# A change to a kernel

A Trainium2 kernel in raw Bass. Each change is traced through the code before it is run; then its result is given, and at the end why.

## The inputs

From the reference program:

~~~python
kernel_name = 'mk_gnn_preln_d4_gnn_r32_550aa0'
~~~

The reference program's inputs, by name, type and shape:

~~~text
x: float32 [3125, 16]
src: int32 [100000]
dst: int32 [100000]
edge_attr_16: float32 [100000, 16]
edge_weight: float32 [100000]
L0_gnn_W1: float32 [64, 32]
L0_gnn_b1: float32 [64]
L0_gnn_W2: float32 [16, 64]
L0_gnn_b2: float32 [16]
L2_gnn_W_gcn: float32 [48, 16]
L2_gnn_W1: float32 [32, 48]
L2_gnn_b1: float32 [32]
L2_gnn_W2: float32 [16, 32]
L2_gnn_b2: float32 [16]
L3_gnn_W1: float32 [16, 128]
L3_gnn_b1: float32 [128]
L3_gnn_W2: float32 [128, 256]
L3_gnn_b2: float32 [256]
L3_gnn_root: float32 [16, 16]
~~~

## The kernel

This version passes the check below. Parts that the changes do not touch are left out, as marked.

~~~python
from contextlib import ExitStack
import concourse.bass as bass
from concourse import mybir
ALU = mybir.AluOpType
ACT = mybir.ActivationFunctionType
AX_X = mybir.AxisListType.X
F32 = mybir.dt.float32
F16 = mybir.dt.float16
BF16 = mybir.dt.bfloat16
I32 = mybir.dt.int32
N = 3125
C = 16
E = 100000
EP = 125
TILES = E // EP
CT = 16
CHUNKS = TILES // CT
PAIRS = CHUNKS // 2
# ... lines 19 to 21 left out
LO = NP * G // H
# ... lines 23 to 25 left out
R0 = 20
OG = 4
HALF = CT // 2
DC = 8
DU = 4
BT = 160
BLOCKS = TILES // BT
BP = BT // (2 * CT)
PT = {1: 4, 2: 10, 3: 3}
UNITS = {n: [(o, min(4, PT[n] - o)) for o in range(0, PT[n], 4)] for n in PT}
# ... lines 36 to 38 left out
SG = 2
# ... lines 40 to 43 left out
EPS = 1e-5
class Chain:
    def __init__(self, engine, sem, base=0):
        self.engine, self.sem, self.base, self.n = engine, sem, base, 0
# ... lines 48 to 56 stand in the diff
    H2 = b1_2.shape[0]
    PC = wg_t.shape[1]
    H3 = b1_3.shape[0]
    OO = C * C
    table0 = nc.dram_tensor("table0", (NP * G, R0), F32, kind="Internal").ap()
# ... lines 62 to 64 left out
    starts = nc.dram_tensor("starts", (E + NP * G, R0), F32, kind="Internal").ap()
# ... lines 66 to 68 left out
    with ExitStack() as ctx:
# ... lines 70 to 76 left out
        iota_lo = sb("iota_lo", [EP, LO], F16)
# ... lines 78 to 81 left out
        b2r_0 = sb("b2r_0", [EP, 2, C])
# ... lines 83 to 92 left out
        ew = sb("ew", [EP, TILES])
# ... lines 94 to 103 left out
        wide = sb("wide", [EP, TILES, C])
# ... lines 105 to 130 left out
        rd = sb("rd", [EP, TILES])
# ... lines 132 to 153 left out
        gat = sb("gat", [EP, 2, CT, 2 * R0])
        lstage = sb("lstage", [EP, 2, 2, CT])
# ... lines 156 to 158 left out
        ab = sb("ab", [EP, CT, 2, C])
        prod = sb("prod", [EP, CT, 7, C])
        dots = sb("dots", [EP, CT, 7])
        inv = sb("inv", [EP, CT, 2])
        co = sb("co", [EP, CT, 2])
        cx = sb("cx", [EP, CT, 2])
        ga = sb("ga", [EP, CT, 2])
        m = sb("m", [EP, CT, 2, C])
        mt = sb("mt", [EP, CT, 2, C])
        part_h = sb("part_h", [EP, 2, 2, C, CT], F16)
        part_b = sb("part_b", [EP, 3, C, CT], BF16)
        packed = sb("packed", [EP, 2, CT, 2, C])
        rs = sb("rs", [EP, 2, CT])
# ... lines 172 to 174 left out
        pr = sb("pr", [EP, 2, C, C])
# ... lines 176 to 184 left out
        p_ab = [p_c, p_d]
        p_w = [p_c, p_d, p_e, p_acc]
# ... lines 187 to 221 left out
        L = range(4)
# ... lines 223 to 226 left out
        s_oh = [sem(f"s_oh{n}") for n in L]
        s_ohfree = [sem(f"s_ohfree{n}") for n in L]
# ... lines 229 to 233 left out
        s_mlp = {n: sem(f"s_mlp{n}") for n in (0, 3)}
        s_mfree = {n: sem(f"s_mfree{n}") for n in (0, 3)}
# ... lines 236 to 239 left out
        s_low = [sem(f"s_low{n}") for n in range(2)]
# ... lines 241 to 265 left out
        def onehot_row(ring, g, d, k):
            return onehot[:, g % 2, d, k, :] if ring == 2 else onehot[:, g // 2 % 2, g % 2, k, :]
# ... lines 268 to 290 left out
        def unit_masked(n, u, s):
            o, tiles = UNITS[n][u]
# ... lines 293 to 306 left out
        def _(sp):
# ... lines 308 to 314 left out
            sp.dma_start(starts[0:E, :].rearrange("(p a b) f -> p a (b f)", p=EP, b=BZ),
                         zero_rows.unsqueeze(1).to_broadcast((EP, TILES // BZ, BZ * R0))).then_inc(s_fill, 16)
            sp.dma_start(ew[:, :], edge_weight.rearrange("(p t) -> p t", p=EP)).then_inc(s_w, 16)
# ... lines 318 to 322 left out
            for d in range(2):
                sp.dma_start(b1c_0[d * H0:(d + 1) * H0, :], b1_0.rearrange("(k a) -> k a", a=1)).then_inc(s_w, 16)
                sp.dma_start(w2_0[d * H0:(d + 1) * H0, d * C:(d + 1) * C], w2_0t).then_inc(s_w, 16)
                sp.dma_start(b2r_0[:, d, :], b2_0.rearrange("(a c) -> a c", a=1).to_broadcast((EP, C))).then_inc(s_w, 16)
# ... lines 327 to 330 left out
            sp.dma_start(b2r_2[:, :], b2_2.rearrange("(a c) -> a c", a=1).to_broadcast((NP, C))).then_inc(s_w, 16)
# ... lines 332 to 342 left out
            def load_attributes(i):
                for s in range(2):
                    sp.wait_ge(s_xt[3], 2 * i + s + 1)
                    sp.dma_start(ea[:, s, :, :].rearrange("p t c -> p (t c)"),
                                 ea_rows[:, bass.ds(i * (2 * CT * C) + s * CT * C, CT * C)]).then_inc(s_ea[s], 16)
            def any_order():
                for n, (table, rows) in enumerate((
# ... lines 350 to 352 left out
                    sp.dma_start(rows_of(table), rows).then_inc(s_tab, 16)
                with sp.Fori(0, PAIRS) as i:
                    load_attributes(i)
            def sorted_order():
                starts_rows = starts[0:E, :].rearrange("(p t) f -> p (t f)", p=EP)
                running_rows = running.rearrange("(p t) c -> p (t c)", p=EP)
                def load_starts(n):
                    sp.wait_ge(s_put, 16 * G * (n + 1))
                    for b in range(BLOCKS):
# ... lines 362 to 364 left out
                        sp.dma_start(zb[0:EP, use % 2, :, :].rearrange("p t f -> p (t f)"),
                                     starts_rows[:, b * BT * R0:(b + 1) * BT * R0]).then_inc(s_z[use % 2], 16)
                def store_running(k, o):
                    sp.wait_ge(s_blk, o + (k * BLOCKS + 1))
                    sp.dma_start(running_rows[:, bass.ds(o * (BT * C), BT * C)],
                                 wide[:, bass.ds(o * BT, BT), :].rearrange("p t c -> p (t c)")).then_inc(s_sd, 16)
# ... lines 371 to 375 left out
                def load_digits(n, i, first=False):
                    for s in range(2):
                        if not first:
                            sp.wait_ge(s_masked[n], (2 * i + s) * UN[n] + (RING[n] - UN[n]))
                        at = bass.ds((i * (2 * CT) + (s * CT + CT - PT[n])) * EP, PT[n] * EP)
                        sp.dma_start(lob[n][:, s], digits_t.rearrange("d t e -> d (t e)")[:, at].unsqueeze(0)
                                     .to_broadcast((NP, 2, PT[n] * EP))).then_inc(s_lob[n][s], 16)
# ... lines 383 to 432 left out
        def _(pool):
            pool.memset(identity[:, :], 0.0).then_inc(s_const, 1)
            pool.wait_ge(s_const, 1)
            pool.affine_select(out=identity[:, :], in_=identity[:, :], compare_op=ALU.not_equal, fill=1.0,
                               base=0, pattern=[[-1, 128]], channel_multiplier=1).then_inc(s_const, 1)
            pool.iota(iota_lo_i, [[1, LO]], base=0, channel_multiplier=0).then_inc(s_const, 1)
            pool.iota(iota_kt_i.rearrange("p (k t) -> p k t", t=DC), [[1, NP], [0, DC]], base=0,
                      channel_multiplier=0).then_inc(s_const, 1)
            pool.iota(spare_i[:, :], [[NP, G]], base=E, channel_multiplier=1).then_inc(s_const, 1)
# ... lines 442 to 444 left out
            pool.affine_select(out=upper[:, :], in_=upper[:, :], compare_op=ALU.is_ge, fill=0.0,
                               base=0, pattern=[[1, NP]], channel_multiplier=-1).then_inc(s_const, 1)
            pool.iota(place_i[:, :], [[NP, B]], base=0, channel_multiplier=1).then_inc(s_const, 1)
            pool.wait_ge(s_in, 80)
            def gather_chunks(n, table, ends_of, row, tiles=CT):
                pool.wait_ge(s_tab, 16 * (n + 1))
                with pool.Fori(0, PAIRS) as i:
                    for s in range(2):
                        pool.wait_ge(s_gfree[n], 2 * i + s + 1)
                        pool.sem_inc(s_pool, 1)
                        pool.tensor_copy(istage[:, s, :, :], ends[:, :, bass.ds(i * (2 * CT) + s * CT, CT)]).then_inc(s_stage, 1)
                        pool.wait_ge(s_stage, 2 * i + s + 1 + n * CHUNKS)
# ... lines 457 to 467 left out
            def sorted_order():
                def put_rows(n, table):
# ... lines 470 to 474 left out
                    pool.indirect_dma_start(first_rows[:, 0:table.shape[1]], None, table,
                                            bass.IndirectOffsetOnAxis(ends[:, 1, 0:1], 0)).then_inc(s_first, 16)
                def get_last(k):
                    pool.wait_ge(s_sd, 16 * BLOCKS * (k + 1))
                    for g in range(G):
                        pool.indirect_dma_start(last_rows[:, g, :], None, running,
                                                bass.IndirectOffsetOnAxis(last_edge[:, g:g + 1], 0)).then_inc(s_last, 16)
# ... lines 482 to 499 left out
        def _(act):
# ... lines 501 to 514 left out
            def squares0(i2):
                act.wait_ge(s_ab, i2 + 1)
                nc.scalar.activation(prod[:, :, 0:2, :], ab[:, :, :, :], ACT.Square).then_inc(s_squares, 1)
# ... lines 518 to 524 left out
            def onehots_s(s, chunk):
                act.wait_ge(s_low[1], chunk + 1)
                act.wait_ge(s_ohfree[1], chunk * (CT // OG) + CT // OG)
# ... lines 528 to 557 left out
            def hidden2(step):
                for q in range(H):
                    act.wait_ge(s_node, step[("hidden", q)])
# ... lines 561 to 585 left out
            def sorted_order():
                def pack(i, s):
                    act.wait_ge(s_gat[0][s], (i + 1) * (CT * 16))
                    nc.scalar.activation(packed[:, s, :, 0, :], gat[:, s, :, 0:C], ACT.Copy)
                    nc.scalar.activation(rs[:, s, :], gat[:, s, :, C], ACT.Copy).then_inc(s_gfree[0], 1)
# ... lines 591 to 612 left out
                with act.Fori(0, PAIRS) as i:
                    for s in range(2):
                        act.wait_ge(s_gat[2][s], (i + 1) * ((CT - PT[2]) * 16))
                        nc.scalar.activation(wide[:, bass.ds(i * (2 * CT) + s * CT, CT - PT[2]), :],
                                             gat[:, s, 0:CT - PT[2], 0:C], ACT.Copy).then_inc(s_gfree[2], 1)
# ... lines 618 to 637 left out
        def _(dve):
            step = {}
# ... lines 640 to 678 left out
            with dve.Fori(0, TILES // DC // DU) as i:
                for s in range(DU):
                    dve.wait_ge(s_cnt_mm, DU * i + s + 1)
                    a, b = digits(s % 2)
                    at = bass.ds(i * (DU * DC) + s * DC, DC)
                    for d in range(2):
                        v.tensor_tensor(a[:, d], place[:, d, at].unsqueeze(1).to_broadcast((EP, NP, DC)),
                                        iota_kt[:, :, :], ALU.is_equal)
                        last = v.tensor_tensor(b[:, d], group[:, d, at].unsqueeze(1).to_broadcast((EP, G, DC)),
                                               iota_kt[:, 0:G, :], ALU.is_equal)
                    last.then_inc(s_cnt_oh, 1)
            roots = [0]
            def mask_high(d):
                v.tensor_tensor(hmask[d], t_f[:, d, :].unsqueeze(1).to_broadcast((EP, H, TILES)),
                                iota_lo[0:EP, 0:H].unsqueeze(2).to_broadcast((EP, H, TILES)), ALU.is_equal)
            def inverse_root(out_ap, in_ap):
# ... lines 695 to 698 left out
                c.link(v.reciprocal(stat[:, 3, :], stat[:, 2, :]))
# ... lines 700 to 702 left out
            def over_channels(ap):
                return ap.unsqueeze(2).to_broadcast((NP, G, C))
            def layernorm_relu():
                c.link(v.tensor_reduce(stat[:, 0, :], nx[:, :, :], AX_X, ALU.add))
                c.link(v.tensor_scalar(stat[:, 0, :], stat[:, 0, :], 1.0 / C, None, ALU.mult))
                c.link(v.tensor_tensor(na[:, :, :], nx[:, :, :], over_channels(stat[:, 0, :]), ALU.subtract))
                c.link(v.tensor_tensor(nb[:, :, :], na[:, :, :], na[:, :, :], ALU.mult))
                c.link(v.tensor_reduce(stat[:, 3, :], nb[:, :, :], AX_X, ALU.add))
# ... lines 711 to 714 left out
            def layer_sums(n, what):
                dve.wait_ge(s_done, n + 1)
                v.tensor_copy(accs[:, :], p_acc[0:NP, 0:LO]).then_inc(s_accs, 1)
                dve.wait_ge(s_node, step[what])
# ... lines 719 to 723 left out
            def onehots(n, chunk, s, g, og, ring, ends_of):
                dve.wait_ge(s_ohfree[n], chunk * (CT // og) + g + 1)
                for k in range(og):
                    for d in ends_of:
# ... lines 728 to 735 stand in the diff
                    last = v.tensor_scalar(lstage[:, s, d, :], lo[d][:, bass.ds(i * (2 * CT) + s * CT, CT)],
                                           0.0, None, ALU.add)
                return last
            def weigh(out2, part, i, s, d):
                mask = hmask[d][:, :, bass.ds(i * (2 * CT) + s * CT, CT)]
# ... lines 741 to 752 stand in the diff
            dve.sem_inc(s_deg, 1)
            c.link(v.tensor_tensor(rdeg[:, :], degs[:, 0, :], degs[:, 1, :], ALU.add))
            c.link(v.tensor_scalar(rdeg[:, :], rdeg[:, :], EPS, None, ALU.max))
# ... lines 756 to 772 left out
            def nodes2(scale):
# ... lines 774 to 776 left out
                for q in range(H):
                    dve.wait_ge(s_node, step[("turned", q)])
                    v.tensor_copy(feat[0:C, 0, :], p_xt[0:C, 0:LO]).then_inc(s_feat, 1)
                    dve.wait_ge(s_node, step[("features", q)])
                    v.tensor_copy(feat[0:PC, 1, :], p_a[0:PC, 0:LO]).then_inc(s_feat, 1)
                dve.wait_ge(s_node, step[("update", H - 1)])
                c.link(v.tensor_tensor(nb[:, :, :], p_c[0:NP, 0:G * C].rearrange("p (g c) -> p g c", g=G),
                                       b2r_2[:, :].unsqueeze(1).to_broadcast((NP, G, C)), ALU.add))
                c.link(v.tensor_tensor(na[:, :, :], nb[:, :, :], nh[:, :, :], ALU.add))
                c.link(v.tensor_tensor(nx[:, :, :], nx[:, :, :], na[:, :, :], ALU.add))
            def rows_3(more=lambda: None):
                layernorm_relu()
                dve.sem_inc(s_feat, 1)
                more()
                for q in range(H):
                    dve.wait_ge(s_node, step[("turned3", q)])
                    v.tensor_copy(feat[0:C, 0, :], p_xt[0:C, 0:LO]).then_inc(s_feat, 1)
                    dve.wait_ge(s_node, step[("rooted", q)])
                    both = p_a[0:NP, 0:B * 2 * C].rearrange("p (b r c) -> p b r c", b=B, r=2)
                    v.tensor_copy(rows3[:, q * B:(q + 1) * B, 1, :], both[:, :, 0, :])
                    v.tensor_copy(ncc[:, q * B:(q + 1) * B, :], both[:, :, 1, :]).then_inc(s_feat, 1)
                v.tensor_copy(rows3[:, :, 0, :], nh[:, :, :]).then_inc(s_rows, 1)
            def nodes3():
# ... lines 800 to 809 stand in the diff
                v.tensor_tensor(prod[:, :, 2, :], a, xs, ALU.mult)
# ... lines 811 to 851 stand in the diff
                link(v.tensor_tensor(pr[:, :, :, :], p_w[j % banks][0:EP, :].rearrange("p (u i o) -> p u i o", u=2, i=C),
                                     rows.unsqueeze(3).to_broadcast((EP, 2, C, C)), ALU.mult))
                dve.sem_inc(s_mfree[3], 1)
                link(v.tensor_reduce(m[:, :, 0, :].rearrange("p (u j) c -> p j u c", u=2)[:, j],
                                     pr[:, :, :, :].rearrange("p u i o -> p u o i"), AX_X, ALU.add))
            def any_order():
# ... lines 858 to 861 left out
                dve.sem_inc(s_ohfree[0], 2)
                dve.sem_inc(s_sfree[0], 2)
                dve.sem_inc(s_mfree[0], 2)
                STEPS0 = 17
                with dve.Fori(0, PAIRS) as i:
# ... lines 867 to 873 stand in the diff
                        dve.wait_ge(s_p1, 2 * i + s + 1)
                        c0.link(v.tensor_tensor(part_h[:, 1].rearrange("p d c t -> p t d c"), m[:, :, :, :],
                                                part_h[:, 0].rearrange("p d c t -> p t d c"), ALU.subtract))
                        dve.wait_ge(s_sfree[0], 2 * i + s + 1)
                        c0.link(stage_low(i, s, (0, 1)))
# ... lines 879 to 881 left out
                        c0.link(last)
                        dve.sem_inc(s_stat[0], 1)
                        build_onehots(0, 2 * i + s, s, 2, (0, 1))
                    assert c0.n == 2 * STEPS0, c0.n
# ... lines 886 to 890 left out
                dve.sem_inc(s_ohfree[1], 4)
                dve.sem_inc(s_sfree[1], 2)
                STEPS1 = 11
                with dve.Fori(0, PAIRS) as i:
# ... lines 895 to 902 stand in the diff
                            last = weigh(stat_m[:, s, q], part_b[:, q], i, s, 0)
                        c1.link(last)
                        dve.sem_inc(s_stat[1], 1)
                        build_onehots(1, 2 * i + s, s, 4, (0,))
                    assert c1.n == 2 * STEPS1, c1.n
# ... lines 908 to 912 left out
                c.link(v.scalar_tensor_tensor(rows2[:, :, 1, :], ncc[:, :, :], SCALE16, rows2[:, :, 0, :],
                                              ALU.mult, ALU.subtract))
                dve.sem_inc(s_rows, 1)
                dve.sem_inc(s_gfree[2], 2)
                dve.sem_inc(s_ohfree[2], 4)
                dve.sem_inc(s_sfree[2], 2)
                STEPS2 = 2
                with dve.Fori(0, PAIRS) as i:
                    c2 = Chain(dve, s_chain[2], i * (2 * STEPS2))
                    for s in range(2):
# ... lines 923 to 925 left out
                        halves = gat[:, s, :, 0:C].bitcast(F16)
# ... lines 927 to 931 left out
                        build_onehots(2, 2 * i + s, s, 4, (1,))
# ... lines 933 to 935 left out
                rows_3()
                dve.sem_inc(s_gfree[3], 2)
                dve.sem_inc(s_ohfree[3], 2)
# ... lines 939 to 970 stand in the diff
                nodes3()
            def sorted_order():
                dve.wait_ge(s_node, step["within"])
                c.link(v.tensor_copy(pos[:, 0, :], p_b[0:NP, G:2 * G]))
                c.link(v.tensor_tensor_scan(pos[:, 1, :], ones[0:NP, 0:G], pos[:, 0, :], 0.0, ALU.mult, ALU.add))
                c.link(v.tensor_tensor(pos[:, 1, :], pos[:, 1, :], pos[:, 0, :], ALU.subtract))
                c.link(v.tensor_tensor(pos[:, 0, :], p_b[0:NP, 0:G], pos[:, 1, :], ALU.add))
                c.link(v.tensor_tensor(pos[:, 1, :], pos[:, 0, :], degs[:, 1, :], ALU.subtract))
# ... lines 979 to 981 left out
                c.link(v.tensor_tensor(pos[:, 1, :], pos[:, 1, :], spare[:, :], ALU.subtract))
                c.link(v.tensor_tensor(pos[:, 1, :], pos[:, 1, :], has[:, :], ALU.mult))
                c.link(v.tensor_tensor(first_edge[:, :], pos[:, 1, :], spare[:, :], ALU.add))
                v.tensor_tensor(oh_place[:, :], dig_l[:, 0:1].to_broadcast((EP, NP)), iota_lo[0:EP, 0:NP], ALU.is_equal)
                c.link(v.tensor_tensor(oh_group[:, :], dig_l[:, 1:2].to_broadcast((EP, G)), iota_lo[0:EP, 0:G],
                                       ALU.is_equal))
# ... lines 988 to 994 left out
                v.tensor_scalar(fold_z[:, 0:C], iota_lo[0:NP, 0:C], row_c[:, 0:1], None, ALU.is_equal)
                c.link(v.tensor_scalar(fold[:, :], iota_lo[0:NP, 0:C], row_c[:, 0:1], None, ALU.is_equal))
                def split_table(rows):
                    by_lo = rows[:, :, :].rearrange("p (h b) c -> p b h c", b=B)
# ... lines 999 to 1002 left out
                    for b in range(B):
                        last = v.scalar_tensor_tensor(low[:, b], by_lo[:, b], SCALE16, high[:, b], ALU.mult, ALU.subtract)
# ... lines 1005 to 1014 left out
                def keep_high(n, s, chunk, u):
                    o, tiles = UNITS[n][u]
# ... lines 1017 to 1027 left out
                def spread_rows(n, channels):
                    for b in range(BLOCKS):
# ... lines 1030 to 1034 left out
                        at = slice(b * BT, (b + 1) * BT)
                        for f in range(channels):
# ... lines 1037 to 1039 left out
                            else:
                                to, start = rd[:, at], rd[:, before:before + 1]
                            last = v.tensor_tensor_scan(to, same[:, at], zb[0:EP, use % 2, :, f],
# ... lines 1043 to 1045 left out
                def scan_block(link, o):
                    at = bass.ds(o * BT, BT)
                    for f in range(C):
                        last = v.tensor_tensor_scan(wide[:, at, f], same[:, at], wide[:, at, f],
                                                    tail[:, f:f + 1], ALU.mult, ALU.add)
                    link(last)
                    link(v.tensor_scalar(tail[:, :], wide[:, bass.ds(o * BT + BT - 1, 1), :].rearrange("p a c -> p (a c)"),
                                         0.0, None, ALU.add))
                    dve.sem_inc(s_blk, 1)
                def carried_sums(k, what):
                    c.link(v.tensor_scalar(tail[:, :], tail[:, :], cont[:, 0:1], None, ALU.mult))
                    v.tensor_tensor(crhs[:, :, :], oh_group[:, :].unsqueeze(2).to_broadcast((EP, G, C)),
                                    tail[:, :].unsqueeze(1).to_broadcast((EP, G, C)), ALU.mult).then_inc(s_crhs, 1)
                    dve.wait_ge(s_last, 16 * G * (k + 1))
                    c.link(v.tensor_tensor(na[:, :, :], last_rows[:, :, :], over_channels(has[:, :]), ALU.mult))
                    dve.wait_ge(s_node, step[what])
# ... lines 1062 to 1069 left out
                dve.sem_inc(s_ohfree[0], 4)
                dve.sem_inc(s_sfree[0], 2)
                dve.sem_inc(s_mfree[0], 2)
                STEPS0 = 16
                F0 = BP * 2 * STEPS0 + 2
                with dve.Fori(0, BLOCKS) as o:
                    with dve.Fori(0, BP) as k:
                        i = o * BP + k
                        c0 = Chain(dve, s_chain[0], o * F0 + k * (2 * STEPS0))
                        for s in range(2):
# ... lines 1080 to 1089 stand in the diff
                            dve.wait_ge(s_sfree[0], 2 * i + s + 1)
                            for q in range(2):
                                last = weigh(stat_h[:, s, q], part_h[:, q, 0], i, s, 0)
                            c0.link(last)
                            dve.sem_inc(s_stat[0], 1)
                        assert c0.n == 2 * STEPS0, c0.n
# ... lines 1096 to 1105 left out
                free_rings(1)
                spread_rows(1, C)
                dve.sem_inc(s_gfree[1], 2)
                dve.sem_inc(s_ohs, 2)
# ... lines 1110 to 1142 stand in the diff
                c.link(v.tensor_tensor(ncc[:, :, :], nh[:, :, :], over_channels(dis[:, :]), ALU.mult))
                c.link(v.memset(tail[:, :], 0.0))
                split_table(ncc)
                dve.sem_inc(s_rows, 1)
                free_rings(2)
                def chunk2(s, chunk, i_next, more=True):
                    keep_high(2, s, chunk, 0)
                    if more:
                        columns(2, i_next, 1 - s, chunk + 1, (0, 1))
                    keep_high(2, s, chunk, 1)
                    if more:
                        columns(2, i_next, 1 - s, chunk + 1, (2, 3))
# ... lines 1155 to 1169 left out
                with dve.Fori((BLOCKS - 1) * BP + LAG, PAIRS - 1) as i:
                    pair2(i)
                chunk2(0, CHUNKS - 2, PAIRS - 1)
                chunk2(1, CHUNKS - 1, None, more=False)
# ... lines 1174 to 1178 left out
                c.link(v.memset(tail[:, :], 0.0))
                dve.sem_inc(s_gfree[3], 2)
                dve.sem_inc(s_mfree[3], 4)
                dve.sem_inc(s_picked[3], 2)
# ... lines 1183 to 1206 stand in the diff
                with dve.Fori(0, BLOCKS - 1) as o:
# ... lines 1208 to 1225 stand in the diff
                nodes3()
            steps_before, roots_before = c.n, roots[0]
            dve.wait_ge(s_flag, 1)
            is_sorted = dve.value_load(flag[0:1, 0:1], min_val=0, max_val=1)
            with dve.If(is_sorted):
                step = sorted_step
                sorted_order()
            c.n, roots[0] = steps_before, roots_before
            with dve.Else():
                step = any_step
                any_order()
        @block.tensor
        def _(pe):
# ... lines 1239 to 1249 left out
            def scatter_group(n, chunk, s, g, og, ring, terms, masks, shared=False):
                if shared and g >= SG:
                    pe.wait_ge(s_ohs, chunk + 3)
                else:
                    pe.wait_ge(s_oh[n], chunk * (SG if shared else CT // og) + g + 1)
                for k in range(og):
                    for d, q in terms:
                        last = te.matmul(acc, masks[:, s, q, :, g * og + k], onehot_row(ring, g, d, k),
                                         start=False, stop=False, skip_group_check=True)
                last.then_inc(s_ohfree[n], 1)
# ... lines 1260 to 1262 left out
            def scatter(n, chunk, s, ring, terms, masks, shared=False):
# ... lines 1264 to 1287 left out
            def mlp0(s, i2):
# ... lines 1289 to 1300 left out
                pe.wait_ge(s_mfree[0], i2 + 1)
# ... lines 1302 to 1307 left out
                last.then_inc(s_mlp[0], 1)
# ... lines 1309 to 1337 left out
            def pick(n, s, chunk, u):
                o, tiles = UNITS[n][u]
# ... lines 1340 to 1347 left out
            def fold_unit(n, s, chunk, u):
                o, tiles = UNITS[n][u]
# ... lines 1350 to 1358 left out
            def layer1():
# ... lines 1360 to 1364 left out
                def chunk1(s, chunk):
                    pick(1, 1 - s, chunk + 1, 0)
                    fold_unit(1, 1 - s, chunk + 1, 0)
                    scatter(1, chunk, s, 4, terms, stat_m, shared=True)
# ... lines 1369 to 1450 left out
            def weights3(i2, j, banks):
                pe.wait_ge(s_hs[3], i2 * 4 + j // 2 + 1)
                pe.wait_ge(s_mfree[3], i2 * HALF + j + 1)
                for u in range(2):
                    at = ((j % 2) * 2 + u) * EP
                    last = te.matmul(p_w[j % banks][0:EP, u * OO:(u + 1) * OO], hid[:, j // 2, at:at + EP],
                                     w2s_3[:, :], start=True, stop=True)
                last.then_inc(s_mlp[3], 1)
            def any_order():
# ... lines 1460 to 1482 left out
                pe.wait_ge(s_stat[3], CHUNKS)
# ... lines 1484 to 1502 left out
            def sorted_order():
# ... lines 1504 to 1512 left out
                def chunk3(chunk, i_next, s_next):
                    turn_attributes(i_next, s_next)
                    for jj in range(4):
                        weights3(chunk, 2 * jj, 4)
                        weights3(chunk, 2 * jj + 1, 4)
                        if jj == 0:
                            pe.wait_ge(s_xts[3], chunk + 2)
                        pe.wait_ge(s_hs[3], chunk * 4 + 4 + jj - 1)
                        hidden_sums(jj)
                        if jj == 1:
                            pick3(s_next, chunk + 1)
                    fold3(s_next, chunk + 1)
# ... lines 1525 to 1563 left out
~~~

## The check

Each version is built for the chip and then run in the instruction-level simulator with its race detector on. The run must end, and the outputs must be finite and agree with the reference within bounds. A version can fail by a data race, a semaphore race, a deadlock, NaN or inf, wrong values, a read of memory that it has not written, or a refusal by the build. The simulator fills memory that was never written with NaN and refuses most reads of bytes that still belong to an earlier tile.

## Change 1, to the kernel above

~~~diff
--- before.py
+++ after.py
@@ -48,9 +48,12 @@
     def mark(self, ins):
         self.n += 1
         ins.then_inc(self.sem, 1)
-    def link(self, ins):
+    def wait(self, back=0):
+        self.engine.wait_ge(self.sem, self.base + self.n - back)
+    def link(self, ins, meanwhile=lambda: None):
         self.mark(ins)
-        self.engine.wait_ge(self.sem, self.base + self.n)
+        meanwhile()
+        self.wait()
 def gnn_program(nc, x, src, dst, edge_attr, edge_weight, w1_0t, b1_0, w2_0t, b2_0,
                 wg_t, w1_2t, b1_2, w2_2t, b2_2, w1_3, b1_3, w2_3, b2_3, root, out):
     H0 = b1_0.shape[0]
@@ -728,8 +731,16 @@
                         last = v.tensor_scalar(onehot_row(ring, g, d, k), iota_lo[0:EP, :],
                                                lstage[:, s, d, g * og + k:g * og + k + 1], None, ALU.is_equal)
                 last.then_inc(s_oh[n], 1)
-            def build_onehots(n, chunk, s, ring, ends_of, groups=CT // OG):
-                for g in range(groups):
+            def onehot_tile(n, chunk, s, t):
+                g, k = t // OG, t % OG
+                if k == 0:
+                    dve.wait_ge(s_ohfree[n], chunk * (CT // OG) + g + 1)
+                row = v.tensor_scalar(onehot_row(4, g, 0, k), iota_lo[0:EP, :], lstage[:, s, 0, t:t + 1], None,
+                                      ALU.is_equal)
+                if k == OG - 1:
+                    row.then_inc(s_oh[n], 1)
+            def build_onehots(n, chunk, s, ring, ends_of):
+                for g in range(CT // OG):
                     onehots(n, chunk, s, g, OG, ring, ends_of)
             def stage_low(i, s, ends_of):
                 for d in ends_of:
@@ -741,12 +752,12 @@
                 return v.tensor_tensor(out2.rearrange("p (h c) t -> p h c t", h=H),
                                        part.unsqueeze(1).to_broadcast((EP, H, C, CT)),
                                        mask.unsqueeze(2).to_broadcast((EP, H, C, CT)), ALU.mult)
-            def split3(link, msg):
+            def split3(c, msg, meanwhile=lambda k: None):
                 parts = [part_b[:, q].rearrange("p c t -> p t c") for q in range(3)]
-                link(v.tensor_copy(parts[0], msg))
-                link(v.tensor_tensor(mt[:, :, 0, :], msg, parts[0], ALU.subtract))
-                link(v.tensor_copy(parts[1], mt[:, :, 0, :]))
-                link(v.tensor_tensor(parts[2], mt[:, :, 0, :], parts[1], ALU.subtract))
+                c.link(v.tensor_copy(parts[0], msg), lambda: meanwhile(5))
+                c.link(v.tensor_tensor(mt[:, :, 0, :], msg, parts[0], ALU.subtract), lambda: meanwhile(6))
+                c.link(v.tensor_copy(parts[1], mt[:, :, 0, :]), lambda: meanwhile(7))
+                c.link(v.tensor_tensor(parts[2], mt[:, :, 0, :], parts[1], ALU.subtract), lambda: meanwhile(8))
             layernorm_relu()
             dve.wait_ge(s_node, node_step["degrees"])
             c.link(v.tensor_copy(degs[:, :, :], p_a[0:NP, 0:2 * G].rearrange("p (d g) -> p d g", d=2)))
@@ -800,10 +811,12 @@
                 c.link(v.tensor_tensor(nb[:, :, :], na[:, :, :], ncc[:, :, :], ALU.add))
                 c.link(v.tensor_tensor(nx[:, :, :], nx[:, :, :], nb[:, :, :], ALU.add))
                 dve.sem_inc(s_rows, 1)
-            def messages0(link, s, chunk, xs, xd, rs, rd, to_dst, between=lambda g: None):
+            def messages0(c, s, chunk, xs, xd, rs, rd, to_dst, onehot_tile=lambda t: None):
+                def step(ins, *tiles):
+                    c.link(ins, lambda: [onehot_tile(t) for t in tiles])
                 dve.wait_ge(s_mlp[0], chunk + 1)
-                link(v.tensor_tensor(ab[:, :, :, :], p_ab[s][0:EP, :].rearrange("p (t d c) -> p t d c", t=CT, d=2),
-                                     b2r_0[:, :, :].unsqueeze(1).to_broadcast((EP, CT, 2, C)), ALU.add))
+                step(v.tensor_tensor(ab[:, :, :, :], p_ab[s][0:EP, :].rearrange("p (t d c) -> p t d c", t=CT, d=2),
+                                     b2r_0[:, :, :].unsqueeze(1).to_broadcast((EP, CT, 2, C)), ALU.add), 0)
                 dve.sem_inc(s_mfree[0], 1)
                 dve.sem_inc(s_ab, 1)
                 a, b = ab[:, :, 0, :], ab[:, :, 1, :]
@@ -811,41 +824,38 @@
                 v.tensor_tensor(prod[:, :, 3, :], b, xd, ALU.mult)
                 v.tensor_tensor(prod[:, :, 4, :], a, xd, ALU.mult)
                 v.tensor_tensor(prod[:, :, 5, :], b, xs, ALU.mult)
-                link(v.tensor_tensor(prod[:, :, 6, :], a, b, ALU.mult))
-                between(0)
+                step(v.tensor_tensor(prod[:, :, 6, :], a, b, ALU.mult), 1, 2)
                 dve.wait_ge(s_squares, chunk + 1)
-                link(v.tensor_reduce(dots[:, :, :], prod[:, :, :, :], AX_X, ALU.add))
-                between(1)
-                link(v.tensor_scalar(inv[:, :, :], dots[:, :, 0:2], 1e-24, 0.5, ALU.max, ALU.mult))
-                link(v.reciprocal(inv[:, :, :], inv[:, :, :]))
-                link(v.tensor_tensor(co[:, :, :], inv[:, :, :], dots[:, :, 2:4], ALU.mult))
-                link(v.tensor_tensor(cx[:, :, :], co[:, :, :], dots[:, :, 6:7].to_broadcast((EP, CT, 2)), ALU.mult))
+                step(v.tensor_reduce(dots[:, :, :], prod[:, :, :, :], AX_X, ALU.add), 3)
+                step(v.tensor_scalar(inv[:, :, :], dots[:, :, 0:2], 1e-24, 0.5, ALU.max, ALU.mult), 4)
+                step(v.reciprocal(inv[:, :, :], inv[:, :, :]), 5)
+                step(v.tensor_tensor(co[:, :, :], inv[:, :, :], dots[:, :, 2:4], ALU.mult), 6)
+                step(v.tensor_tensor(cx[:, :, :], co[:, :, :], dots[:, :, 6:7].to_broadcast((EP, CT, 2)), ALU.mult), 7)
                 v.tensor_tensor(ga[:, :, 0], dots[:, :, 4], cx[:, :, 1], ALU.subtract)
-                link(v.tensor_tensor(ga[:, :, 1], dots[:, :, 5], cx[:, :, 0], ALU.subtract))
-                link(v.tensor_tensor(ga[:, :, :], ga[:, :, :], inv[:, :, :], ALU.mult))
-                between(2)
-                link(v.tensor_tensor(mt[:, :, :, :], ab[:, :, :, :],
-                                     co[:, :, :].unsqueeze(3).to_broadcast((EP, CT, 2, C)), ALU.mult))
+                step(v.tensor_tensor(ga[:, :, 1], dots[:, :, 5], cx[:, :, 0], ALU.subtract), 8)
+                step(v.tensor_tensor(ga[:, :, :], ga[:, :, :], inv[:, :, :], ALU.mult), 9)
+                step(v.tensor_tensor(mt[:, :, :, :], ab[:, :, :, :],
+                                     co[:, :, :].unsqueeze(3).to_broadcast((EP, CT, 2, C)), ALU.mult), 10)
                 v.tensor_tensor(m[:, :, 0, :], xd, mt[:, :, 1, :], ALU.subtract)
-                link(v.tensor_tensor(m[:, :, 1, :], xs, mt[:, :, 0, :], ALU.subtract))
-                link(v.tensor_tensor(mt[:, :, :, :], ab[:, :, :, :],
-                                     ga[:, :, :].unsqueeze(3).to_broadcast((EP, CT, 2, C)), ALU.mult))
-                link(v.tensor_tensor(m[:, :, :, :], m[:, :, :, :], mt[:, :, :, :], ALU.subtract))
+                step(v.tensor_tensor(m[:, :, 1, :], xs, mt[:, :, 0, :], ALU.subtract), 11)
+                step(v.tensor_tensor(mt[:, :, :, :], ab[:, :, :, :],
+                                     ga[:, :, :].unsqueeze(3).to_broadcast((EP, CT, 2, C)), ALU.mult), 12)
+                step(v.tensor_tensor(m[:, :, :, :], m[:, :, :, :], mt[:, :, :, :], ALU.subtract), 13)
                 v.tensor_tensor(m[:, :, 0, :], m[:, :, 0, :], rd, ALU.mult)
-                link(v.tensor_tensor(to_dst, m[:, :, 1, :], rs, ALU.mult))
+                step(v.tensor_tensor(to_dst, m[:, :, 1, :], rs, ALU.mult), 14, 15)
                 dve.sem_inc(s_msg, 1)
-                between(3)
-            def messages1(link, i, s, xd):
+            def messages1(c, i, s, xd, meanwhile=lambda k: None):
                 xs = gat[:, s, :, 0:C]
-                link(v.tensor_scalar(mt[:, :, 0, :], xs, 0.9, 5.0, ALU.mult, ALU.add))
-                link(v.scalar_tensor_tensor(mt[:, :, 1, :], xd, 0.1, mt[:, :, 0, :], ALU.mult, ALU.add))
+                c.link(v.tensor_scalar(mt[:, :, 0, :], xs, 0.9, 5.0, ALU.mult, ALU.add), lambda: meanwhile(0))
+                c.link(v.scalar_tensor_tensor(mt[:, :, 1, :], xd, 0.1, mt[:, :, 0, :], ALU.mult, ALU.add),
+                       lambda: meanwhile(1))
                 v.reciprocal(mt[:, :, 0, :], mt[:, :, 1, :])
-                link(v.tensor_tensor(m[:, :, 0, :], xs, xd, ALU.mult))
+                c.link(v.tensor_tensor(m[:, :, 0, :], xs, xd, ALU.mult), lambda: meanwhile(2))
                 dve.sem_inc(s_gfree[1], 1)
-                link(v.tensor_tensor(m[:, :, 1, :], m[:, :, 0, :], mt[:, :, 0, :], ALU.mult))
-                link(v.tensor_tensor(m[:, :, 0, :], m[:, :, 1, :],
-                                     ew[:, bass.ds(i * (2 * CT) + s * CT, CT)].unsqueeze(2)
-                                     .to_broadcast((EP, CT, C)), ALU.mult))
+                c.link(v.tensor_tensor(m[:, :, 1, :], m[:, :, 0, :], mt[:, :, 0, :], ALU.mult), lambda: meanwhile(3))
+                c.link(v.tensor_tensor(m[:, :, 0, :], m[:, :, 1, :],
+                                       ew[:, bass.ds(i * (2 * CT) + s * CT, CT)].unsqueeze(2)
+                                       .to_broadcast((EP, CT, C)), ALU.mult), lambda: meanwhile(4))
             def use_weights(link, s, chunk, j, banks):
                 dve.wait_ge(s_mlp[3], chunk * HALF + j + 1)
                 rows = gat[:, s, :, :].rearrange("p (u j) f -> p j u f", u=2)[:, j, :, 0:C]
@@ -867,7 +877,7 @@
                     c0 = Chain(dve, s_chain[0], i * (2 * STEPS0))
                     for s in range(2):
                         dve.wait_ge(s_gat[0][s], (i + 1) * (2 * CT * 16))
-                        messages0(c0.link, s, 2 * i + s, gat[:, s, :, 0:C], gat[:, s, :, R0:R0 + C],
+                        messages0(c0, s, 2 * i + s, gat[:, s, :, 0:C], gat[:, s, :, R0:R0 + C],
                                   gat[:, s, :, C:C + 1].to_broadcast((EP, CT, C)),
                                   gat[:, s, :, R0 + C:R0 + C + 1].to_broadcast((EP, CT, C)), m[:, :, 1, :])
                         dve.sem_inc(s_gfree[0], 1)
@@ -895,8 +905,8 @@
                     c1 = Chain(dve, s_chain[1], i * (2 * STEPS1))
                     for s in range(2):
                         dve.wait_ge(s_gat[1][s], (i + 1) * (2 * CT * 16))
-                        messages1(c1.link, i, s, gat[:, s, :, R0:R0 + C])
-                        split3(c1.link, m[:, :, 0, :])
+                        messages1(c1, i, s, gat[:, s, :, R0:R0 + C])
+                        split3(c1, m[:, :, 0, :])
                         dve.wait_ge(s_sfree[1], 2 * i + s + 1)
                         c1.link(stage_low(i, s, (0,)))
                         for q in range(3):
@@ -939,32 +949,33 @@
                 dve.sem_inc(s_sfree[3], 2)
                 dve.sem_inc(s_mfree[3], 2)
                 STEPS3 = 2 * HALF + 7
-                def weigh_messages(link, i, s, chunk):
+                def weigh_messages(c, i, s, chunk):
+                    link = c.link
                     link(v.tensor_tensor(m[:, :, 1, :], m[:, :, 0, :], gat[:, s, :, C:2 * C], ALU.add))
                     dve.sem_inc(s_gfree[3], 1)
-                    split3(link, m[:, :, 1, :])
+                    split3(c, m[:, :, 1, :])
                     dve.wait_ge(s_sfree[3], chunk + 1)
                     link(stage_low(i, s, (1,)))
                     for q in range(3):
                         last = weigh(stat_m[:, s, q], part_b[:, q], i, s, 1)
                     link(last)
                     dve.sem_inc(s_stat[3], 1)
-                def finish_and_begin(link, i, s, chunk, i_next):
-                    weigh_messages(link, i, s, chunk)
+                def finish_and_begin(c, i, s, chunk, i_next):
+                    weigh_messages(c, i, s, chunk)
                     dve.wait_ge(s_gat[3][1 - s], (i_next + 1) * (CT * 16))
                     for g in range(HALF):
                         onehots(3, chunk, s, g, 2, 2, (1,))
-                        use_weights(link, 1 - s, chunk + 1, g, 2)
+                        use_weights(c.link, 1 - s, chunk + 1, g, 2)
                 dve.wait_ge(s_gat[3][0], CT * 16)
                 for j in range(HALF):
                     use_weights(c.link, 0, 0, j, 2)
                 with dve.Fori(0, PAIRS - 1) as i:
                     c3 = Chain(dve, s_chain[3], i * (2 * STEPS3))
-                    finish_and_begin(c3.link, i, 0, 2 * i, i)
-                    finish_and_begin(c3.link, i, 1, 2 * i + 1, i + 1)
+                    finish_and_begin(c3, i, 0, 2 * i, i)
+                    finish_and_begin(c3, i, 1, 2 * i + 1, i + 1)
                     assert c3.n == 2 * STEPS3, c3.n
-                finish_and_begin(c.link, PAIRS - 1, 0, CHUNKS - 2, PAIRS - 1)
-                weigh_messages(c.link, PAIRS - 1, 1, CHUNKS - 1)
+                finish_and_begin(c, PAIRS - 1, 0, CHUNKS - 2, PAIRS - 1)
+                weigh_messages(c, PAIRS - 1, 1, CHUNKS - 1)
                 for g in range(HALF):
                     onehots(3, CHUNKS - 1, 1, g, 2, 2, (1,))
                 sums_to(na, 3, "sums3")
@@ -1080,10 +1091,10 @@
                             at = bass.ds(i * (2 * CT) + s * CT, CT)
                             stage_low(i, s, (0,)).then_inc(s_low[0], 1)
                             dve.wait_ge(s_low[0], 2 * i + s + 1)
-                            messages0(c0.link, s, 2 * i + s, packed[:, s, :, 0, :], packed[:, s, :, 1, :],
+                            messages0(c0, s, 2 * i + s, packed[:, s, :, 0, :], packed[:, s, :, 1, :],
                                       rs[:, s, :].unsqueeze(2).to_broadcast((EP, CT, C)),
                                       rd[:, at].unsqueeze(2).to_broadcast((EP, CT, C)), wide[:, at, :],
-                                      between=lambda g: onehots(0, 2 * i + s, s, g, OG, 4, (0,)))
+                                      onehot_tile=lambda t: onehot_tile(0, 2 * i + s, s, t))
                             dve.wait_ge(s_p1, 2 * i + s + 1)
                             c0.link(v.tensor_tensor(part_h[:, 1, 0].rearrange("p c t -> p t c"), m[:, :, 0, :],
                                                     part_h[:, 0, 0].rearrange("p c t -> p t c"), ALU.subtract))
@@ -1110,33 +1121,36 @@
                 dve.sem_inc(s_ohfree[1], 4)
                 dve.sem_inc(s_sfree[1], 2)
                 STEPS1 = 10
-                def chunk1(link, i, s, chunk, i_next, more=True):
+                def chunk1(c, i, s, chunk, i_next, more=True):
+                    tiles = {2: (0,), 3: (1,), 4: (2, 3), 5: (4,), 6: (5,), 7: (6,), 8: (7,)}
+                    def meanwhile(k):
+                        for t in tiles.get(k, ()):
+                            onehot_tile(1, chunk, s, t)
                     dve.wait_ge(s_ohs, chunk + 1)
                     stage_low(i, s, (0,)).then_inc(s_low[1], 1)
+                    dve.wait_ge(s_low[1], chunk + 1)
                     dve.wait_ge(s_gat[1][s], (i + 1) * ((CT - PT[1]) * 16))
                     dve.wait_ge(s_put_in[1], chunk + 3)
-                    messages1(link, i, s, wide[:, bass.ds(i * (2 * CT) + s * CT, CT), :])
+                    messages1(c, i, s, wide[:, bass.ds(i * (2 * CT) + s * CT, CT), :], meanwhile)
                     if more:
                         columns(1, i_next, 1 - s, chunk + 1, range(B))
-                    dve.wait_ge(s_low[1], chunk + 1)
-                    build_onehots(1, chunk, s, 4, (0,), SG)
-                    split3(link, m[:, :, 0, :])
+                    split3(c, m[:, :, 0, :], meanwhile)
                     if more:
                         keep_high(1, 1 - s, chunk + 1, 0)
                     dve.wait_ge(s_sfree[1], chunk + 1)
                     for q in range(3):
                         last = weigh(stat_m[:, s, q], part_b[:, q], i, s, 0)
-                    link(last)
+                    c.link(last)
                     dve.sem_inc(s_stat[1], 1)
                 columns(1, 0, 0, 0, range(B))
                 keep_high(1, 0, 0, 0)
                 with dve.Fori(0, PAIRS - 1) as i:
                     c1 = Chain(dve, s_chain[1], i * (2 * STEPS1))
-                    chunk1(c1.link, i, 0, 2 * i, i)
-                    chunk1(c1.link, i, 1, 2 * i + 1, i + 1)
+                    chunk1(c1, i, 0, 2 * i, i)
+                    chunk1(c1, i, 1, 2 * i + 1, i + 1)
                     assert c1.n == 2 * STEPS1, c1.n
-                chunk1(c.link, PAIRS - 1, 0, CHUNKS - 2, PAIRS - 1)
-                chunk1(c.link, PAIRS - 1, 1, CHUNKS - 1, None, more=False)
+                chunk1(c, PAIRS - 1, 0, CHUNKS - 2, PAIRS - 1)
+                chunk1(c, PAIRS - 1, 1, CHUNKS - 1, None, more=False)
                 sums_to(na, 1, "sums1")
                 nodes1()
                 layernorm_relu()
@@ -1183,24 +1197,41 @@
                 dve.sem_inc(s_masked[3], 1)
                 dve.sem_inc(s_folded[3], 2)
                 dve.sem_inc(s_put_in[3], 1)
-                STEPS3 = 2 * HALF + 1
+                STEPS3 = HALF + 2
                 F3 = BP * 2 * STEPS3 + 2
                 def keep_high3(s, chunk):
                     dve.wait_ge(s_picked[3], chunk + 3)
                     dve.wait_ge(s_folded[3], chunk + 1)
                     v.scalar_tensor_tensor(masked3[:, s, :], lob[3][:, s, 1, :], row_high[:, 0:1],
                                            p_pick[0:NP, 0:PT[3] * EP], ALU.is_equal, ALU.mult).then_inc(s_masked[3], 1)
-                def chunk3(link, i, s, chunk, i_next, more=True):
+                def chunk3(c, i, s, chunk, i_next, more=True):
+                    weighted = (pr[:, :, :, :], ab[:, :, :, :].rearrange("p (u i) d c -> p u i (d c)", u=2)
+                                .rearrange("p u i (e o) -> p u (i e) o", e=2))
+                    rows = gat[:, s, :, 0:C].rearrange("p (u j) c -> p j u c", u=2)
+                    sums = m[:, :, 0, :].rearrange("p (u j) c -> p j u c", u=2)
+                    def multiply(j):
+                        dve.wait_ge(s_mlp[3], chunk * HALF + j + 1)
+                        c.mark(v.tensor_tensor(weighted[j % 2],
+                                               p_w[j % 4][0:EP, :].rearrange("p (u i o) -> p u i o", u=2, i=C),
+                                               rows[:, j].unsqueeze(3).to_broadcast((EP, 2, C, C)), ALU.mult))
+                    def add_up(j):
+                        dve.sem_inc(s_mfree[3], 1)
+                        return v.tensor_reduce(sums[:, j], weighted[j % 2].rearrange("p u i o -> p u o i"), AX_X, ALU.add)
                     dve.wait_ge(s_gat[3][s], (i + 1) * ((CT - PT[3]) * 16))
                     dve.wait_ge(s_put_in[3], chunk + 2)
-                    for j in range(HALF):
-                        use_weights(link, s, chunk, j, 4)
-                        if more and j == 0:
+                    multiply(0)
+                    for j in range(1, HALF):
+                        multiply(j)
+                        c.wait(back=1)
+                        add_up(j - 1)
+                        if more and j == 1:
                             columns(3, i_next, 1 - s, chunk + 1, range(B))
                         if more and j == HALF // 2:
                             keep_high3(1 - s, chunk + 1)
+                    c.wait()
+                    c.link(add_up(HALF - 1))
                     at = bass.ds(i * (2 * CT) + s * CT, CT)
-                    link(v.tensor_tensor(wide[:, at, :], m[:, :, 0, :], gat[:, s, :, C:2 * C], ALU.add))
+                    c.link(v.tensor_tensor(wide[:, at, :], m[:, :, 0, :], gat[:, s, :, C:2 * C], ALU.add))
                     dve.sem_inc(s_gfree[3], 1)
                 columns(3, 0, 0, 0, range(B))
                 keep_high3(0, 0)
@@ -1208,18 +1239,18 @@
                     with dve.Fori(0, BP) as k:
                         i = o * BP + k
                         c3 = Chain(dve, s_chain[3], o * F3 + k * (2 * STEPS3))
-                        chunk3(c3.link, i, 0, 2 * i, i)
-                        chunk3(c3.link, i, 1, 2 * i + 1, i + 1)
+                        chunk3(c3, i, 0, 2 * i, i)
+                        chunk3(c3, i, 1, 2 * i + 1, i + 1)
                         assert c3.n == 2 * STEPS3, c3.n
                     cb = Chain(dve, s_chain[3], o * F3 + F3 - 2)
                     scan_block(cb.link, o)
                 i0 = (BLOCKS - 1) * BP
                 with dve.Fori(0, BP - 1) as k:
                     c3 = Chain(dve, s_chain[3], k * (2 * STEPS3) + (BLOCKS - 1) * F3)
-                    chunk3(c3.link, k + i0, 0, 2 * (k + i0), k + i0)
-                    chunk3(c3.link, k + i0, 1, 2 * (k + i0) + 1, k + (i0 + 1))
-                chunk3(c.link, PAIRS - 1, 0, CHUNKS - 2, PAIRS - 1)
-                chunk3(c.link, PAIRS - 1, 1, CHUNKS - 1, None, more=False)
+                    chunk3(c3, k + i0, 0, 2 * (k + i0), k + i0)
+                    chunk3(c3, k + i0, 1, 2 * (k + i0) + 1, k + (i0 + 1))
+                chunk3(c, PAIRS - 1, 0, CHUNKS - 2, PAIRS - 1)
+                chunk3(c, PAIRS - 1, 1, CHUNKS - 1, None, more=False)
                 scan_block(c.link, BLOCKS - 1)
                 carried_sums(2, "carry3")
                 c.link(v.tensor_copy(na[:, :, :], nb[:, :, :]))
~~~

### Trace

1. The diff, hunk by hunk.
- `Chain` gains `wait(back)`, and `link` takes a `meanwhile` that runs between the mark and the wait.
- `onehot_tile` writes one row of `onehot` (ring 4, d = 0). It waits on `s_ohfree[n]` at k = 0 and increments `s_oh[n]` at k = 3. `build_onehots` loses `groups`.
- `split3`, `messages0` and `messages1` take a Chain; one-hot tiles go into their link gaps.
- The any-order callers pass `c0`, `c1`, `c3` or `c` instead of `.link`.
- Sorted layer 0 passes `onehot_tile`.
- Sorted layer 1 moves the `s_low[1]` wait up and spreads 8 tiles.
- Sorted layer 3 alternates products between `pr` and `ab`, with `STEPS3 = HALF + 2`.

2. Chain counts. `messages0` has 14 steps: ab, prod, dots, inv, reciprocal, co, cx, two for ga, mt, m, mt, m, to_dst. Adding `part_h` and the weighing gives 16, the sorted `STEPS0`. The any-order path adds `stage_low`, giving 17. Layer 1 is 5 + 4 + 1 = 10 sorted and 11 any-order. Sorted layer 3 has 8 marks, one linked sum and one linked add, so 10 = HALF + 2. `F3` adds the two links of `scan_block`. Any-order layer 3 is 16 + 1 + 4 + 1 + 1 = 23 = 2·8 + 7. All asserts hold.

3. Does `link` with `meanwhile` still wait for its own instruction? The mark raises n first, `onehot_tile` never touches the chain semaphore, and `self.wait()` then asks for base + n. The dependent instruction still follows that wait.

4. Tile coverage. Layer 0 uses 0; 1,2; 3; 4 to 13 singly; 14,15: all 16, ascending. Layer 1 uses 0; 1; 2,3; 4; 5; 6; 7: eight tiles, which is SG·OG. Rows 3 and 7 raise `s_oh[1]` twice per chunk, matching PE's `chunk * (SG if shared else CT // og) + g + 1`. VectorE is a strict FIFO, so the last row's increment covers the three before it. Row addresses equal `onehot_row(4, g, 0, k)` as before.

5. Is `lstage` ready at the first tile? In layer 0, `stage_low(...).then_inc(s_low[0], 1)` and its wait stand before `messages0`. In layer 1 the `s_low[1]` wait now stands directly after `stage_low`, before `messages1`. Closed. The slot is rewritten two chunks later, with many chain waits between.

6. Layer 1 blocking. Tile 0 now precedes `columns(chunk+1)`. It asks for `s_ohfree[1] >= 4*chunk + 1`. Chunk 0 needs 1 against the initial 4. Chunk 1 needs 5, so PE's scatter of chunk 0 group 0 must be done. PE runs `pick(1, 1 - s, chunk + 1, 0)`, `fold_unit`, then `scatter(1, chunk, ...)`. For PE chunk 0 those need columns and high digits of chunk 1, both produced in VectorE's chunk 0 (`columns(...)`, `keep_high(1, 1 - s, chunk + 1, 0)`). So scatter 0 needs nothing from VectorE's chunk 1, and no cycle appears. A middle chunk repeats this, and the last has no `columns`.

7. Layer 0 blocking. Tile 0 waits for `s_ohfree[0] >= 4*chunk + 1` before `sem_inc(s_mfree[0], 1)` and `sem_inc(s_ab, 1)`; earlier the wait came after both. Could PE need those to reach scatter of chunk-1? `mlp0` waits for i2 + 1 with 2 initial, so `mlp0(c+1)` needs only the increment of chunk c-1. A cycle would need PE to place `mlp0(c+2)` before scatter c-1, or ScalarE to hold work PE needs there behind `squares0(c)`. The PE and ScalarE layer 0 orders are left out, so the printed lines show no cycle. This remains a residual risk.

8. `split3` and `messages1` data order. mt, m and part_b are still read only after their links' waits. The unlinked reciprocal into mt[0] precedes the linked `m[:, :, 0, :]` product in the FIFO, so that wait covers it.

9. Layer 3 shapes. `ab` is [125, 16, 2, 16]. The first rearrange gives [125, 2, 8, 32], the second [125, 2, 16, 16], both mergeable by contiguous strides. This equals `pr`'s 512 elements per partition. `rows[:, j]` is [125, 2, 16] broadcast over o, and `sums[:, j]` is [125, 2, 16]. The product reads one PSUM input, which VectorE allows. `ab`'s last ScalarE reader was layer 0's `squares0`, ordered by `s_squares`.

10. Layer 3 pipeline. Trip j = 1: multiply(0) marks 1 into `pr`, multiply(1) marks 2 into `ab`, `c.wait(back=1)` asks for 1, then add_up(0) frees bank 0 and reads `pr`. The read follows its writer's completion. At j = 4, n = 5, the wait is for 4 and add_up(3) reads `ab`. After j = 7, `c.wait()` asks for 8, add_up(7) is linked as 9, and the add as 10. Both marks come from one FIFO engine, so a value of n - 1 can only mean the earlier product.

11. Does multiply(2) overwrite `pr` while add_up(0) reads it? No semaphore wait orders add_up(j-1) before multiply(j+1). Both are VectorE instructions, however. The Trainium skill calls that queue strict FIFO and says the next op does not start until the pipe empties; its warning concerns a read after a write. Here an older read precedes a newer write with identical streaming order, so the read has been taken. The unlinked `m` slices are all completed before the linked ninth mark.

12. Layer 3 PE credits. `weights3` for product j asks for `chunk*8 + j + 1` against 4 initial, so it needs frees through j-4. Before multiply(j), frees through j-2 have been issued, so four banks suffice. `columns` needs products 0 and 1 only, both issued by PE before `pick3` at jj = 1. `keep_high3` comes after multiply(4), as it formerly followed product 4. Each free follows completion of its product, so no bank is refilled under a read.

13. Names. The local `step` in `messages0` shadows the dictionary only inside that function, which never indexes it. Printed callers of the changed helpers all pass a Chain, and no printed caller still passes `groups`.

14. Forecast. No certain fault was found. The riskiest new access is multiply(j+1) over the buffer of add_up(j-1), closed by VectorE's strict FIFO with a read before a write. The second risk is the earlier `s_ohfree[0]` wait in layer 0, whose partners are partly left out. A pass is the likelier result.

Verdict before the run: it passes the check (chance of passing: 77 in 100).

### Result

The version failed with a data race.

~~~text
RaceCondition: Single-core race (core 0)
WRITE(pr) without proper synchronization with prior op READ(pr) which is DVE instruction #4708, but this WRITE is only synchronized with DVE instructions through #4706.
Prior Instruction I-4789 : DVE TensorReduce out=[dt.float32@m_set:[[512, 125], [256, 2], [1, 16]]] in=[dt.float32@pr_set:[[512, 125], [256, 2], [1, 16], [16, 16]]] op=AluOpType.add axis=AxisListType.X 
Current Instruction I-4801 : DVE TensorTensor wait:S[s_mlp3]>=R[DVE_tmp_4798] out=[dt.float32@pr_set:[[512, 125], [1, 512]]] in=[dt.float32@p_e_set:[[512, 125], [1, 512]], dt.float32@gat_set+80:[[1280, 125], [320, 2], [1, 16], [0, 16]]] op=AluOpType.mult  update:S[s_chain3]++1
~~~

## Trying a fix

Step 11 names the pair and wrongly excuses it: `add_up(0)` (I-4789, DVE #4708) reads `pr`; `multiply(2)` (I-4801, bank `p_e`) overwrites it, synchronized only through #4706. FIFO order is no completion wait. Linking `add_up(j - 1)` supplies it, for `ab` too, making 8 + 8 + 1 = `2 * HALF + 1` marks.

~~~diff
--- before.py
+++ after.py
@@ -1198,5 +1198,5 @@
                 dve.sem_inc(s_folded[3], 2)
                 dve.sem_inc(s_put_in[3], 1)
-                STEPS3 = HALF + 2
+                STEPS3 = 2 * HALF + 1
                 F3 = BP * 2 * STEPS3 + 2
                 def keep_high3(s, chunk):
@@ -1224,5 +1224,5 @@
                         multiply(j)
                         c.wait(back=1)
-                        add_up(j - 1)
+                        c.link(add_up(j - 1))
                         if more and j == 1:
                             columns(3, i_next, 1 - s, chunk + 1, range(B))
~~~

Each sum now completes before the next product can overwrite its buffer, and each product still precedes the previous sum. The counts are 17 marks per chunk, and `F3` follows `STEPS3`. Bank frees keep their place and the new wait needs VectorE alone, so no new deadlock is expected. A fault hidden behind the first, in the final nodes, remains the main risk. Chance of passing: 88 in 100.

The patched version passed the check.

The run confirms that linking each sum removes the reported race in `pr` and leaves none in `ab`, with the 17 marks; it was not run on a chip. The wait is real order, so the fault is cured. Given up is issuing the next product before the sum has completed; from j = 2 `c.wait(back=1)` waits for nothing new, and for j = 7 the link is earlier than needed. `columns` and `keep_high3` now also follow that wait.

## Why change 1 failed

The race detector's message decides the case: for a write by a VectorE compute instruction over bytes that an earlier one read, it counts a wait or an explicit drain that covers the read's completion, not the queue's order. In the old kernel `link` in `use_weights` waited after each reduce, before the next product. Harm on a chip is not shown by this run: the Trainium skill's VectorE page measures stale same-engine reads after writes, and this pair is a write after a read.

The trace in hindsight. Step 11 went wrong. It asked the right question and found that "No semaphore wait orders add_up(j-1) before multiply(j+1)", then closed it with "so the read has been taken". That took FIFO issue order as proof that the older read ends before the newer write begins.

Its "identical streaming order" was false too: the reduce reads `pr` rearranged as `u o i`, while the product writes it as `u i o`, straight through. The VectorE page it leaned on also says that an op that is not held starts earlier, and that the pipeline flush is not a data-visibility fence.

The printed code showed the answer. In the new `chunk3` the last chain wait before `multiply(j + 1)` is the `c.wait(back=1)` for the mark of `multiply(j - 1)`, which stands before `add_up(j - 1)` in the queue and so cannot cover it.

Step 14 repeated the false closure by calling this very access closed. Step 2's count of 10 = HALF + 2 held for that version, but of the eight sums it tracked only `add_up(7)`. Steps 4, 6 and 12 hold: the patched version keeps those one-hot and bank-credit lines.

To carry over. When a change takes out waits between VectorE instructions, check each reused buffer for a wait or an explicit drain that covers its last reader before the next write; the same queue does not satisfy the race detector.
